# A change to a kernel

A Trainium2 kernel in Tile. Each change is traced through the code before it is run; then its result is given, and at the end why.

## The inputs

From the reference program:

~~~python
kernel_name = 'mk_xattn_seq_d2_seqx_r4_242e9b'
~~~

The reference program's inputs, by name, type and shape:

~~~text
x: float32 [2, 1024, 256]
ctx_1024: float32 [2, 64, 256]
mask_BxS2_ik0: int32 [2, 64]
L0_xattn_sa_ln_g: float32 [256]
L0_xattn_sa_ln_b: float32 [256]
L0_xattn_sa_in_w: float32 [768, 256]
L0_xattn_sa_in_b: float32 [768]
L0_xattn_sa_out_w: float32 [256, 256]
L0_xattn_sa_out_b: float32 [256]
L0_xattn_ca_q_ln_g: float32 [256]
L0_xattn_ca_q_ln_b: float32 [256]
L0_xattn_ca_kv_ln_g: float32 [256]
L0_xattn_ca_kv_ln_b: float32 [256]
L0_xattn_ca_in_w: float32 [768, 256]
L0_xattn_ca_in_b: float32 [768]
L0_xattn_ca_out_w: float32 [256, 256]
L0_xattn_ca_out_b: float32 [256]
L0_xattn_moe_ln_g: float32 [256]
L0_xattn_moe_ln_b: float32 [256]
L0_xattn_router_w: float32 [8, 256]
L0_xattn_router_b: float32 [8]
L0_xattn_e_fc1_w: float32 [8, 1024, 256]
L0_xattn_e_fc1_b: float32 [8, 1024]
L0_xattn_e_fc2_w: float32 [8, 256, 1024]
L0_xattn_e_fc2_b: float32 [8, 256]
L1_xattn_ln0_w: float32 [256]
L1_xattn_ln0_b: float32 [256]
L1_xattn_qkv_w: float32 [768, 256]
L1_xattn_sa_proj_w: float32 [256, 256]
L1_xattn_ln1_w: float32 [256]
L1_xattn_ln1_b: float32 [256]
L1_xattn_q_w: float32 [256, 256]
L1_xattn_k_w: float32 [256, 256]
L1_xattn_v_w: float32 [256, 256]
L1_xattn_ca_proj_w: float32 [256, 256]
L1_xattn_ln2_w: float32 [256]
L1_xattn_ln2_b: float32 [256]
L1_xattn_fc1_w: float32 [1024, 256]
L1_xattn_fc1_b: float32 [1024]
L1_xattn_fc2_w: float32 [256, 1024]
L1_xattn_fc2_b: float32 [256]
~~~

## The kernel

This version passes the check below. Parts that the changes do not touch are left out, as marked.

~~~python
from contextlib import ExitStack
import concourse.bass as bass
import concourse.tile as tile
from concourse import mybir
from concourse.masks import make_identity
from concourse._compat import with_exitstack
F32 = mybir.dt.float32
I32 = mybir.dt.int32
U32 = mybir.dt.uint32
AF = mybir.ActivationFunctionType
ALU = mybir.AluOpType
AX = mybir.AxisListType
PSUM = bass.MemoryType.PSUM
ENG = mybir.EngineType
P = 128
B, S, D, H, DH = 2, 1024, 256, 16, 16
SK = 64
E, DFF = 8, 1024
NT = B * S // P
TB = S // P
HP = H * 32
# ... lines 22 to 27 stand in the diff
NSLOT = 2 * B * S // 256 + E - 1
NMORE = NSLOT - E
PART = B * S
NROWS = 18 * 1024
M_TOK, M_E0, M_G0, M_G1 = range(4)
WIDE = D + 4
LNS = ["sa", "cq", "ckv", "moe", "ln0", "ln1", "ln2"]
C_LN = {n: 4 * i for i, n in enumerate(LNS)}
C_Q = [28 + 8 * i for i in range(4)]
C_K = [32 + 8 * i for i in range(4)]
# ... lines 38 to 44 left out
C_RB = 131
C_VB = 132
NCOL = 137
R_SEL = 0
NROW = 128
W_O, W_V, W_Q, W_K = 0, 512, 1024, 1536
NSELF = 2048
X_Q, NCROSS = 512, 1536
X_K, X_V, NCTX = 0, 1024, 1536
# ... lines 54 to 62 stand in the diff
    def add(self, steps, cost, **k):
        self.tasks.append(Task(steps, cost, **k))
    def advance(self, t, cell=0):
        cost = next(t.steps, None)
# ... lines 67 to 73 stand in the diff
        return cost
    def step(self, cell):
        while True:
            able = [t for t in self.tasks if t.first <= cell and self.made.issuperset(t.after)]
# ... lines 78 to 84 stand in the diff
        for t in sorted(self.tasks, key=lambda t: t.last):
            cost += max(0.0, t.left)
            most = max(most, cost / max(1, t.last - cell))
        return most
    def until(self, mark):
        for t in [t for t in self.tasks if t.mark == mark]:
            for m in t.after:
                self.until(m)
# ... lines 93 to 104 stand in the diff
    tc: tile.TileContext,
    x_in: bass.AP,
    ctx_in: bass.AP,
    mask_in: bass.AP,
# ... lines 109 to 118 left out
):
    nc = tc.nc
    const = ctx.enter_context(tc.tile_pool(name="const", bufs=1))
    wpool = ctx.enter_context(tc.tile_pool(name="wpool", bufs=1))
    small = ctx.enter_context(tc.tile_pool(name="small", bufs=2))
    psum = ctx.enter_context(tc.tile_pool(name="psum", bufs=1, space=PSUM))
    ctx.enter_context(
# ... lines 126 to 128 left out
    free = list(range(8))
    def bank():
        i = free.pop(0)
        return i, banks[:, i, :]
# ... lines 133 to 135 left out
    cols = const.tile([P, NCOL], F32, name="cols")
# ... lines 137 to 141 left out
        of, n, tag = (cross_w, NCROSS, "wc") if i % 2 else (self_w, NSELF, "ws")
# ... lines 143 to 145 left out
    nc.sync.dma_start(out=cols, in_=cols_in)
    load_x(1)
    load_attention(0)
    obs = [small.tile([P, D], F32, tag="xn", name=f"ob{i}", bufs=6) for i in range(2)]
# ... lines 150 to 155 left out
    mask_i = const.tile([1, B * SK], I32, name="mask_i")
    nc.sync.dma_start(out=mask_i, in_=mask_in)
    rw = const.tile([P, 2, E], F32, name="rw")
    nc.sync.dma_start(out=rw, in_=router_w)
    tri = const.tile([P, P], F32, name="tri")
    nc.sync.dma_start(out=tri, in_=tri_in)
    ident = const.tile([P, P], F32, name="ident")
    make_identity(nc, ident)
# ... lines 164 to 167 left out
    spread = [const.tile([P, 4, P], F32, name=f"spread{i}") for i in range(2)]
    spread_c = const.tile([P, 4, P], F32, name="spread_c")
    for t in (*spread, spread_c):
# ... lines 171 to 175 left out
    mask_f = const.tile([1, B * SK], F32, name="mask_f")
    bias_out = [const.tile([P, D], F32, name=f"bias_out{i}") for i in range(2)]
    kbd = const.tile([P, 4, B, 4 * SK], F32, name="kbd")
    vbd = const.tile([P, B, H // 2, 64], F32, name="vbd")
    nc.gpsimd.memset(kbd, 0.0)
    nc.gpsimd.memset(vbd, 0.0)
    for u in range(2):
        half = slice(SK * u, SK * (u + 1))
# ... lines 184 to 206 stand in the diff
            xns.append(xn)
        return xns
    def turned(xns):
        i, tp = bank()
        tp = tp.rearrange("p (k n) -> p k n", k=2)
        for n, xn in enumerate(xns):
            for k in range(2):
                nc.tensor.transpose(tp[:, k, n * P : (n + 1) * P], xn[:, k * P : (k + 1) * P], ident)
        return i, tp
    def affine(dst, i, tp, ln):
        c = C_LN[ln]
        for k in range(2):
            nc.scalar.activation(
                dst[:, k, :], tp[:, k, :], AF.Identity,
# ... lines 221 to 237 stand in the diff
    def add_bias(first, nt, bias):
        for t0 in range(first, first + nt, 2):
            xb = x_sb[:, t0 : t0 + 2, :]
            nc.gpsimd.tensor_tensor(xb, xb, bias.unsqueeze(1).to_broadcast([P, 2, D]), ALU.add)
    def project_task(src, w, first, t0, n):
        i, p = bank()
        p = p.rearrange("p (c d) -> p c d", d=D)
        for c in range(n):
            for k in range(2):
                nc.tensor.matmul(
                    p[:, c, :],
                    lhsT=src[:, k, (t0 + c) * P : (t0 + c + 1) * P],
# ... lines 250 to 253 left out
        xb = x_sb[:, first : first + n, :]
        nc.vector.tensor_tensor(xb, xb, p[:, :n, :], ALU.add)
        free.append(i)
        yield 2.0
    def fold_bias(i):
        w = weights[i]
        vbc = small.tile([P, 2, P], F32, tag="xn", name=f"vbc{i}", bufs=6)
        c = C_VB + 2 * i
        nc.vector.tensor_copy(vbc, cols[:, c : c + 2].unsqueeze(2).to_broadcast([P, 2, P]))
        n, pb = bank()
# ... lines 264 to 274 left out
    def compact(o, dst, sm, at):
        for j in range(4):
            nc.sync.dma_start(
                out=dst[at + DH * j : at + DH * (j + 1), :], in_=o[32 * j : 32 * j + DH, :]
# ... lines 279 to 291 left out
    def divide(dst, by):
        nc.gpsimd.tensor_tensor(dst, dst, by, ALU.mult)
    def self_attention(layer, tail, extra, when_ready):
        att = 2 * layer
        w = weights[att]
        names = f"s{layer}"
        opool = tail.enter_context(tc.tile_pool(name=f"opool{layer}", bufs=2))
        vpool = tail.enter_context(tc.tile_pool(name=f"vpool{layer}", bufs=2))
        pools = ExitStack()
        qpool = pools.enter_context(tc.tile_pool(name=f"qpool{layer}", bufs=1, side="right"))
        KS = [qpool.tile([P, S], F32, name=f"KS{layer}{i}") for i in range(NK)]
        QS = [qpool.tile([P, 512], F32, name=f"QS{layer}{i}") for i in range(4)]
        for i in range(NK):
            nc.gpsimd.tensor_copy(KS[i], cols[:, C_ONE : C_ONE + 1].to_broadcast([P, S]))
            if i < 4:
                nc.gpsimd.memset(QS[i], 0.0)
        stream, later = Stream(), {}
        def at_cell(cell, go):
            later.setdefault(cell, []).append(go)
        extra(stream, vpool, at_cell)
        ncell = 64 * B
        xT, V, ot, sums, acc = {}, {}, {}, {}, {}
        QB, mx = {}, {}
        exps = {}
        now = [-99]
        def norm(b):
            xT[b] = vpool.tile([P, 2, S], F32, tag="xT", name=f"xT_{names}{b}", bufs=1)
            yield from norm_task(
                b * TB, TB, "sa" if layer == 0 else "ln0", xT[b], f"{names}{b}"
            )
            if layer == 0:
# ... lines 323 to 325 left out
        def values(b):
            V[b] = vpool.tile([P, TB, H, VW], F32, tag="v", name=f"v_{names}{b}")
            nc.gpsimd.memset(V[b].rearrange("p c h d -> p (c h) d")[:, :, DH:], 1.0)
            for c0 in range(0, TB, 2):
                i, p = bank()
                p = p.rearrange("p (c d) -> p c d", d=D)
                for n in range(2):
                    for k in range(2):
                        nc.tensor.matmul(
                            p[:, n, :],
                            lhsT=xT[b][:, k, (c0 + n) * P : (c0 + n + 1) * P],
# ... lines 337 to 344 left out
                free.append(i)
                yield 2.0
        def project_heads(b, pair, blks, at, bias, tag):
            stage = qpool.tile(
                [P, 512 * len(blks)], F32, tag=tag, name=f"{tag}_{names}{b}{pair}{blks[0]}"
            )
            for n, blk in enumerate(blks):
                i, p = bank()
                for k in range(2):
                    nc.tensor.matmul(
                        p,
                        lhsT=w[:, at + k * D + pair * P : at + k * D + (pair + 1) * P],
                        rhs=xT[b][:, k, blk * 512 : (blk + 1) * 512],
# ... lines 358 to 360 left out
                nc.scalar.activation(
                    stage[:, 512 * n : 512 * (n + 1)], p, AF.Identity,
                    bias=cols[:, bias + pair : bias + pair + 1],
                )
                free.append(i)
                yield stage
        def spread_head(dst, stage, j, queue):
            queue.dma_start(
                out=dst[32 * (j % 4) : 32 * (j % 4) + DH, :], in_=stage[DH * j : DH * (j + 1), :]
            )
# ... lines 371 to 389 stand in the diff
            for sk in project_heads(0, 0, (0, 1), W_K, C_K[att], "stk"):
                pass
            for j in range(8):
# ... lines 393 to 395 left out
        def add_heads(h):
            if h == 0:
                stream.add(first_heads(), 5.2, mark=("Q", 0), after=[("norm", 0)])
                return
            b, qh, g = h // 8, h // 4 % 2, h % 4
            last = 8 * h - LEAD - 4
            if qh == 0:
                first = -99 if b == 0 else 8 * (4 + 4 * b + g + 1 - NK) + 10
                stream.add(
                    keys(b, g // 2), 3.6, first=first, last=last, mark=("K", h),
                    after=[("norm", b)],
                )
            stream.add(
                queries(b, qh, g // 2), 1.8, first=8 * (h - 3) if h >= 4 else -99,
                last=last, mark=("Q", h), after=[("norm", b)],
            )
        def need_heads(h):
            if h % 2 == 0:
                if h // 4 % 2 == 0 and h > 0:
                    stream.until(("K", h))
                stream.until(("Q", h))
        def largest(h):
            mxp = spread[h % 2]
            n, mt = bank()
            for i in range(4):
                nc.tensor.transpose(mt[:, i * P : (i + 1) * P], mxp[:, i, :], ident)
            QB[h] = qpool.tile([P, 512], F32, tag="qb", name=f"qb_{names}{h}", bufs=2)
            nc.vector.tensor_tensor(QB[h], QS[h % 4], mt, ALU.subtract)
            free.append(n)
            yield 0.75
        def finish(h, cell):
            b, qh, g = h // 8, h // 4 % 2, h % 4
            if g == 0:
                ot[b, qh] = opool.tile([P, 2, 512], F32, tag="ot", name=f"ot_{names}{b}{qh}")
            if g % 2 == 0:
                sums[g // 2] = small.tile([P, 32], F32, tag="sums", name=f"sums_{names}{h}")
            sm = sums[g // 2]
            dst = ot[b, qh][:, g // 2, :]
            compact(acc.pop(h), dst, sm, 64 * (g % 2))
            if g % 2 == 1:
                by = opool.tile([P, 512], F32, tag="by", name=f"by_{names}{h}", bufs=1)
                made = []
                at_cell(cell + 1, lambda: made.append(invert(sm)))
                at_cell(cell + 2, lambda: spread_out(made[0], by))
                at_cell(cell + 3, lambda: divide(dst, by))
                if g == 3:
                    at_cell(cell + 4, lambda: project(b, qh))
        def project(b, qh):
            def go():
# ... lines 445 to 451 stand in the diff
            K = KS[(4 * b + g) % NK]
            i, sc = bank()
            if kind == "a":
                qc, kh = divmod(n, 2)
                r = slice(32 * j, 32 * j + DH)
                if h not in mx:
                    mx[h] = small.tile([P, 4, 4, 2], F32, tag="mx", name=f"mx_{names}{h}", bufs=3)
# ... lines 459 to 472 left out
            def drain():
                pt = qpool.tile([P, 512], F32, tag="p1", name=f"pt_{names}{cell}{j}", bufs=12)
                nc.scalar.activation(pt, sc, AF.Exp, scale=SCALE)
                exps[cell, j] = pt
            return i, drain
        def slot(parts):
            drains = [score(*p) for p in parts]
            for i, drain in drains[::2] + drains[1::2] if len(parts) == 4 else drains:
                drain()
                free.append(i)
        def product(cell):
            h, kc = divmod(cell, 8)
            b, g = h // 8, h % 4
            if kc == 0:
                stream.until(("values", b))
            n, o = bank()
            for c in (0, 1):
                for j in range(4):
                    nc.tensor.matmul(
                        o[32 * j : 32 * j + VW, :],
                        lhsT=V[b][:, kc + c, 4 * g + j, :],
                        rhs=exps.pop((cell + c, j)),
# ... lines 495 to 504 left out
            free.append(n)
            if kc == TB - 2:
                at_cell(cell + 4, lambda: finish(h, cell + 4))
        folded = [fold_bias(i) for i in range(2)] if layer == 0 else None
        stream.add(norm(0), 4.0, mark=("norm", 0))
        stream.until(("norm", 0))
        add_heads(0)
        need_heads(0)
        stream.add(values(0), 8.0, last=0, mark=("values", 0), after=[("norm", 0)])
# ... lines 514 to 516 left out
        stream.add(norm(1), 4.0, first=30, last=64 - LEAD - 16, mark=("norm", 1))
        for h in range(8, 16, 2):
            add_heads(h)
        stream.add(
            values(1), 8.0, first=34, last=62, mark=("values", 1),
            after=[("norm", 1)] + (["filled"] if layer == 0 else []),
        )
        owed = 0.0
        for cell in range(-LEAD, ncell + 2):
            now[0] = cell
# ... lines 527 to 535 left out
            elif s or a:
                slot(s + a)
            if ahead % 8 == 7 and has_a:
                h = ahead // 8
                nc.vector.tensor_reduce(spread[h % 2][:, :, DH::32], mx.pop(h), AX.X, ALU.max)
                stream.add(largest(h), 0.75, first=cell + 1, last=cell + 2, mark=("QB", h))
            if (cell + 1) % 8 == 0 and 0 <= cell + 1 < ncell:
                stream.until(("QB", (cell + 1) // 8))
            for go in later.pop(cell, []):
                go()
            owed = min(owed, 3.0) + max(stream.pace(cell), 0.0 if has_a and has_b else 2.0)
# ... lines 547 to 550 left out
            elif cell < 0 and cell % 2 == 0:
                continue
            most = 3.0 if cell >= 0 else 4.0
            while owed > 0.6 and most > 0.0:
                cost = stream.step(cell)
                if cost is None:
                    break
                owed -= cost
                most -= cost
        pools.close()
        return stream, later
    def context_load(layer, pool):
        w = pool.tile([P, NCTX], F32, tag="cq", name=f"w_ctx{layer}")
        nc.sync.dma_start(out=w, in_=ctx_w[layer])
        c = pool.tile([P, B, D], F32, tag="cx", name=f"ctx{layer}")
# ... lines 566 to 570 left out
    def context_task(layer, w, c, pool):
        att = 2 * layer + 1
        kv = pool.tile([P, 2, B * P], F32, tag="p1", name=f"kvT{layer}", bufs=4)
# ... lines 574 to 581 stand in the diff
            affine(kv, i, tp, "ckv")
        else:
            i, tp = turned([src(t) for t in range(B)])
            nc.scalar.copy(kv, tp)
            free.append(i)
        yield 1.0
        yield 0.0
        i, pk = bank()
        pk = pk.rearrange("p (g b k) -> p g b k", g=4, b=B)
        for g in range(4):
            for k in range(2):
                nc.tensor.matmul(
                    pk[:, g],
                    lhsT=w[:, X_K + k * HP + g * P : X_K + k * HP + (g + 1) * P],
                    rhs=kv[:, k, :].rearrange("p (b c) -> p b c", b=B)[:, :, :SK],
                    start=(k == 0),
                    stop=(k == 1 and layer == 0),
                )
            if layer == 1:
                nc.tensor.matmul(
                    pk[:, g], lhsT=rows[:, R_SEL : R_SEL + P],
                    rhs=mask_f.rearrange("p (b c) -> p b c", b=B), start=False, stop=True,
# ... lines 604 to 606 left out
        for g in range(4):
            for j in range(4):
                r = slice(32 * j, 32 * j + 32)
                nc.scalar.activation(
                    kbd[r, g, :, SK * j : SK * (j + 1)], pk[r, g], AF.Identity,
                    bias=cols[r, C_K[att] + g : C_K[att] + g + 1],
                )
            yield 0.3
        free.append(i)
        i, pv = bank()
        pv = pv.rearrange("p (b d) -> p b d", b=B)
        for b in range(B):
            for k in range(2):
                nc.tensor.matmul(
                    pv[:, b, :],
                    lhsT=kv[:, k, b * P : (b + 1) * P],
# ... lines 623 to 627 left out
        for u in range(2):
            half = slice(SK * u, SK * (u + 1))
            for b in range(B):
                nc.scalar.copy(
                    vbd[half, b, :, 32 * u : 32 * u + DH],
                    pv[half, b, :].rearrange("p (r v d) -> p r v d", v=2, d=DH)[:, :, u, :],
                )
# ... lines 635 to 650 stand in the diff
            for k in range(2):
                nc.tensor.matmul(
                    p,
                    lhsT=w[:, X_Q + k * HP + g * P : X_Q + k * HP + (g + 1) * P],
                    rhs=xT[:, k, :],
                    start=(k == 0),
                    stop=(k == 1),
                )
            nc.scalar.activation(
                q[:, g, :], p, AF.Identity, bias=cols[:, C_Q[att] + g : C_Q[att] + g + 1]
# ... lines 661 to 667 stand in the diff
                p = p.rearrange("p (g n) -> p g n", g=2)
                for n in range(2):
                    g = 2 * gp + n
# ... lines 671 to 677 left out
                nc.vector.tensor_reduce(
                    mxp[:, t, :].rearrange("p (j r) -> p r j", r=32)[
# ... lines 680 to 682 left out
                    AX.X,
                    ALU.max,
                )
# ... lines 686 to 692 stand in the diff
        mts = pool.tile([P, 512], F32, tag="osb", name=f"mts_{name}", bufs=2)
        nc.scalar.copy(mts, mt)
        free.append(i)
# ... lines 696 to 705 stand in the diff
            got = [bank() for _ in range(2)]
            for r in range(2):
                half = slice(64 * r, 64 * (r + 1))
# ... lines 709 to 715 left out
            for r in range(2):
                pt = pool.tile([P, 512], F32, tag="p1", name=f"pt_{name}{g}{r}", bufs=4)
                nc.scalar.activation(pt, got[r][1], AF.Exp, scale=SCALE)
                free.append(got[r][0])
                pts.append(pt)
            return pts
        def product(g, pts):
            i, o = bank()
# ... lines 724 to 731 left out
            osb = pool.tile([P, 512], F32, tag="osb", name=f"osb_{name}{g}", bufs=2)
            nc.scalar.copy(osb, o)
            free.append(i)
            return lambda: compact(osb, ot[:, g // 2, :], sums[g // 2], 64 * (g % 2))
        todo, made, by = [], {}, {}
        def turn(n, step):
            if step == 0:
                made[n] = invert(sums[n])
            elif step == 1:
                by[n] = pool.tile([P, 512], F32, tag="by", name=f"by_{name}{n}")
                spread_out(made[n], by[n])
            else:
                divide(ot[:, n, :], by[n])
        held = None
        for g in range(5):
            if g < 4:
                pts = scores(g)
            if todo:
                todo.pop(0)()
            if held is not None:
                todo.append(product(*held))
            held = (g, pts)
# ... lines 754 to 770 stand in the diff
    results = tc.dram_tile([2 * B * S + NROWS, D], F32, name="results")
    def apart(group, ins):
        tc.declare_no_dep(ins.ins, group=group, reason="distinct rows")
        tc.add_to_no_dep_group(group, ins.ins)
    def fill(t, n):
        half = t[:, 4 * (n % 2) : 4 * (n % 2) + 4, :]
        if n < 2:
            nc.gpsimd.memset(half[:, :, :], 0.0)
            nc.gpsimd.memset(half[:, :, D + M_E0], -1.0)
            nc.gpsimd.tensor_scalar(
                half[:, :, D + M_TOK], cols[:, C_FILL : C_FILL + 4], 512.0 * n, None, ALU.add
# ... lines 782 to 788 left out
            in_=half.rearrange("p n c -> p (n c)"),
        )
    def dispatch_task(unit, pool):
# ... lines 792 to 835 stand in the diff
        hots = [pool.tile([P, 4, E], F32, tag=f"hot{k}", name=f"hot{k}_{name}") for k in range(2)]
        for k in range(2):
            hot = hots[k]
            nc.vector.tensor_reduce(mx[:, k, :], lg, AX.X, ALU.max)
            nc.vector.tensor_tensor(hot, lg, mx[:, k, :].unsqueeze(2).to_broadcast(shape), ALU.is_equal)
            nc.vector.tensor_tensor(hot, hot, desc_b, ALU.mult)
# ... lines 842 to 848 stand in the diff
                    xd[:, :, D + M_E0], first, -1.0, float(E), ALU.mult, ALU.add
                )
        h0, h1 = [h.rearrange("p t e -> p e t") for h in hots]
        chosen = small.tile([P, E, 4], F32, tag="chosen", name=f"chosen_{name}")
        upto = small.tile([P, E, 4], F32, tag="upto", name=f"upto_{name}")
        before = small.tile([P, E, 4], F32, tag="before", name=f"before_{name}")
# ... lines 855 to 865 left out
            nc.vector.tensor_copy(inside, upto[:, :, 3])
        else:
            nc.vector.tensor_tensor(
# ... lines 869 to 875 stand in the diff
        nc.tensor.matmul(
            pk, lhsT=ones, rhs=before.rearrange("p e t -> p (e t)"), start=False, stop=True
        )
        ga = small.tile([P, 2, 4], F32, tag="ga", name=f"ga_{name}")
        nc.vector.tensor_tensor(ga[:, 1, :], mx[:, 1, :], mx[:, 0, :], ALU.subtract)
        nc.scalar.activation(ga[:, 1, :], ga[:, 1, :], AF.Exp)
        place = small.tile([P, E, 4], F32, tag="place", name=f"place_{name}")
        nc.vector.tensor_tensor(
            place,
            pk.rearrange("p (e t) -> p e t", e=E),
            cols[:, C_BASE : C_BASE + E].unsqueeze(2).to_broadcast([P, E, 4]),
            ALU.add,
        )
        free.append(i)
        nc.vector.tensor_scalar(ga[:, 0, :], ga[:, 1, :], 1.0, None, ALU.add)
        nc.vector.reciprocal(ga[:, 0, :], ga[:, 0, :])
        nc.vector.tensor_copy(xd[:, :, D + M_G0], ga[:, 0, :])
# ... lines 893 to 899 stand in the diff
            nc.vector.tensor_tensor(mine, hots[k], place.rearrange("p e t -> p t e"), ALU.mult)
# ... lines 901 to 907 stand in the diff
                    "sorted",
                    nc.gpsimd.indirect_dma_start(
                        out=sorted_rows[:, :],
# ... lines 911 to 916 left out
    def slots():
        i, pn = bank()
        nc.tensor.matmul(pn[:, :E], lhsT=ones, rhs=inside, start=True, stop=True)
# ... lines 920 to 926 stand in the diff
            cols[:, C_TILE : C_TILE + E].unsqueeze(1).to_broadcast([P, E, E]),
            ALU.is_gt,
        )
        nt = small.tile([P, E], F32, tag="ntl", name="ntl")
# ... lines 931 to 937 stand in the diff
            over, number.unsqueeze(2).to_broadcast(shape), upto.unsqueeze(1).to_broadcast(shape), ALU.is_ge
        )
        who = const.tile([P, NMORE], F32, name="who")
        nc.vector.tensor_reduce(who, over, AX.X, ALU.add)
        si = const.tile([P, 2, NMORE], I32, name="si")
        row = const.tile([P, NMORE], F32, name="row")
        nc.vector.tensor_scalar(row, who, float(E - 1), None, ALU.min)
        nc.vector.tensor_copy(si[:, 0, :], row)
        nc.vector.tensor_tensor(over, over, nt.unsqueeze(1).to_broadcast(shape), ALU.mult)
        nc.vector.tensor_reduce(row, over, AX.X, ALU.add)
# ... lines 948 to 956 left out
    def mixture(slotw, early):
        load_attention(2)
        pools = ExitStack()
        epool = pools.enter_context(tc.tile_pool(name="epool", bufs=2))
        rows_of, w_of = {}, dict(enumerate(early))
        si = who = None
        def number(i, s, low, top):
            return nc.values_load(
# ... lines 965 to 968 left out
                skip_runtime_bounds_check_because="made from counts that add up to 4096",
# ... lines 970 to 973 left out
        def load_rows(s):
            xs = epool.tile([P, 2, WIDE], F32, tag="xs", name=f"xs_{s}", bufs=3)
# ... lines 976 to 980 left out
        def turn(s):
            xs = rows_of.pop(s)
            i, tp = bank()
            tp = tp.rearrange("p (k n) -> p k n", k=2)
            for k in range(2):
                for h in range(2):
                    nc.tensor.transpose(
                        tp[:, k, h * P : (h + 1) * P], xs[:, h, k * P : (k + 1) * P], ident
                    )
            xT = epool.tile([P, 2, 256], F32, tag="xsT", name=f"xsT_{s}")
            affine(xT, i, tp, "moe")
            other = small.tile([P, 2], F32, tag="other", name=f"other_{s}")
# ... lines 993 to 996 left out
            to = small.tile([P, 2], U32, tag="to", name=f"to_{s}", bufs=4)
            tof = small.tile([P, 2], F32, tag="tof", name=f"tof_{s}")
            nc.vector.scalar_tensor_tensor(
                tof, other, float(B * S), xs[:, :, D + M_TOK], ALU.mult, ALU.add
            )
            nc.vector.tensor_copy(to, tof)
            gate = small.tile([P, 2], F32, tag="gate", name=f"gate_{s}", bufs=4)
# ... lines 1004 to 1006 left out
            return xT, to, gate
        def first(s, xT, between):
            w = w_of[s]
            h1 = epool.tile([P, 8, 256], F32, tag="h1", name=f"h1_s{s}")
            for f0 in range(0, 8, 2):
                i, ph = bank()
# ... lines 1013 to 1061 left out
        held = None
        for s in range(NSLOT):
            xT, to, gate = turned
            nxt = {}
            def between():
                if s + 1 < NSLOT:
                    nxt["t"] = turn(s + 1)
            h1 = first(s, xT, between)
            if s == 0:
                si, who = slots()
            if held is not None:
                second(*held)
# ... lines 1074 to 1077 left out
            held = (s, h1, to, gate)
            turned = nxt.get("t")
        second(*held)
        ys = []
        for blk in range(4):
            for k in range(2):
                y = epool.tile([P, 4, D], F32, tag="y", name=f"y_{blk}{k}", bufs=8)
                r = k * B * S + blk * 512
# ... lines 1086 to 1088 left out
                ys.append(y)
        for blk in range(4):
            xb = x_sb[:, 4 * blk : 4 * blk + 4, :]
            for k in range(2):
                nc.vector.tensor_tensor(xb, xb, ys[2 * blk + k], ALU.add)
        pools.close()
    def forward_norm(blk, hT, w2):
        yield from norm_task(4 * blk, 4, "ln2", hT, f"f{blk}")
        add_bias(4 * blk, 4, w2[:, W_B2 - W_2 : W_B2 - W_2 + D])
    def forward_task(blk, hT, w1, w2, pool):
        name = f"f{blk}"
        h1 = pool.tile([P, 8, 512], F32, tag="fh", name=f"h1_{name}")
        for f in range(8):
            i, ph = bank()
            for k in range(2):
                at = W_1 + k * DFF + f * P
                nc.tensor.matmul(
                    ph, lhsT=w1[:, at : at + P], rhs=hT[:, k, :], start=(k == 0), stop=(k == 1)
                )
            at = W_B1 - W_2 + f
            nc.scalar.activation(h1[:, f, :], ph, AF.Gelu, bias=w2[:, at : at + 1])
            free.append(i)
            yield 1.72
        for t0 in range(0, 4, 2):
            i, py = bank()
            py = py.rearrange("p (h d) -> p h d", d=D)
            for n in range(2):
                t = t0 + n
                for f in range(8):
                    nc.tensor.matmul(
                        py[:, n, :],
                        lhsT=h1[:, f, t * P : (t + 1) * P],
                        rhs=w2[:, f * D : (f + 1) * D],
# ... lines 1122 to 1126 left out
            at = 4 * blk + t0
            nc.vector.tensor_tensor(x_sb[:, at : at + 2, :], x_sb[:, at : at + 2, :], py, ALU.add)
            free.append(i)
            nc.sync.dma_start(out=out_view[:, at : at + 2, :], in_=x_sb[:, at : at + 2, :])
            yield 2.0
    def prepare(folded):
        nc.vector.tensor_copy(mask_f, mask_i)
        nc.vector.tensor_scalar(mask_f, mask_f, -1.0, 40000.0, ALU.add, ALU.mult)
        nc.vector.tensor_scalar(desc, cols[:, C_IOTA : C_IOTA + E], -1.0, float(E), ALU.mult, ALU.add)
# ... lines 1136 to 1141 stand in the diff
        w, c = context_load(layer, cpool)
        made = []
        def extra(stream, vpool, at_cell):
            if layer == 0:
# ... lines 1146 to 1148 left out
                    at_cell(n - 6, lambda n=n: fill(t, n))
                at_cell(nfill - 6, lambda: stream.made.add("filled"))
            else:
                at_cell(104, lambda: made.extend(forward_weights(vpool)))
# ... lines 1153 to 1166 stand in the diff
    def forward_weights(pool):
        w1 = pool.tile([P, W_2], F32, tag="xT", name="w_ff1", bufs=1)
        nc.sync.dma_start(out=w1, in_=ff_w[E, :, :W_2])
# ... lines 1170 to 1190 stand in the diff
    with ExitStack() as tail:
        stream, later, made = block(1, tail)
        w1, w2 = made
        fpool = tail.enter_context(tc.tile_pool(name="fpool", bufs=1, side="right"))
# ... lines 1195 to 1207 stand in the diff
    l0 = {k[len("L0_xattn_") :]: v for k, v in a.items() if k.startswith("L0_xattn_")}
    l1 = {k[len("L1_xattn_") :]: v for k, v in a.items() if k.startswith("L1_xattn_")}
    f32 = np.float32
    def heads_out(w):
# ... lines 1212 to 1251 left out
    cols = np.zeros((P, NCOL), f32)
    lns = {
        "sa": (l0["sa_ln_g"], l0["sa_ln_b"]),
        "cq": (l0["ca_q_ln_g"], l0["ca_q_ln_b"]),
        "ckv": (l0["ca_kv_ln_g"], l0["ca_kv_ln_b"]),
        "moe": (l0["moe_ln_g"], l0["moe_ln_b"]),
        "ln0": (l1["ln0_w"], l1["ln0_b"]),
        "ln1": (l1["ln1_w"], l1["ln1_b"]),
        "ln2": (l1["ln2_w"], l1["ln2_b"]),
    }
    for n, (g, b) in lns.items():
        cols[:, C_LN[n] : C_LN[n] + 2] = g.reshape(2, P).T
        cols[:, C_LN[n] + 2 : C_LN[n] + 4] = b.reshape(2, P).T
    def head_columns(bias, places):
        t = np.zeros((4, 4, 32), f32)
        if bias is not None:
            t[..., :DH] = bias.reshape(4, 4, DH)
# ... lines 1269 to 1274 left out
    cols[:, C_Q[0] : C_Q[0] + 2] = s_b[0].reshape(2, P).T
    cols[:, C_K[0] : C_K[0] + 2] = s_b[1].reshape(2, P).T
    for i, q, k in ((1, c_b[0], c_b[1]), (3, None, None)):
        cols[:, C_Q[i] : C_Q[i] + 4] = head_columns(q, lambda g: [DH + 4] if i == 3 else [])
        cols[:, C_K[i] : C_K[i] + 4] = head_columns(k, lambda g: [DH + g])
    cols[:, C_ONE] = np.arange(P) % 32 == DH
    cols[:, C_VB : C_VB + 2] = s_b[2].reshape(2, P).T
    cols[:, C_VB + 2 : C_VB + 4] = c_b[2].reshape(2, P).T
    cols[:, C_IOTA : C_IOTA + E] = np.arange(E, dtype=f32)
    cols[:, C_BASE : C_BASE + E] = PART * np.arange(E, dtype=f32)
    cols[:, C_TOK : C_TOK + NT] = P * np.arange(NT)[None, :] + np.arange(P)[:, None]
    cols[:, C_FILL : C_FILL + 4] = B * S + 4 * np.arange(P)[:, None] + np.arange(4)[None, :]
# ... lines 1287 to 1328 left out
~~~

## The check

Each version is built for the chip and then run in the instruction-level simulator with its race detector on. The run must end, and the outputs must be finite and agree with the reference within bounds. A version can fail by a data race, a semaphore race, a deadlock, NaN or inf, wrong values, a read of memory that it has not written, or a refusal by the build. The simulator fills memory that was never written with NaN and refuses most reads of bytes that still belong to an earlier tile. Tile gives a tile its slot at its first write; tiles of one tag take their slots in the order in which the code first writes them, while other ready work may be reordered; a deadlock over slots is found when the kernel is built.

## Change 1, to the kernel above

~~~diff
--- before.py
+++ after.py
@@ -22,6 +22,8 @@
 SCALE = 0.25
 EPS = 1e-5
 LEAD = 10
+CELL = 2.9
+DUE = [[100, 150, 190, 999], [68, 102, 136, 999]]
 VW = 20
 NK = 5
 NPAIR = 2 * 2 * B * 2 * 2
@@ -54,9 +56,9 @@
 W_1, W_2, W_B2, W_B1 = 0, 2048, 4096, 4352
 NFF = 4360
 class Task:
-    def __init__(self, steps, cost, first=-99, last=9999, mark=None, after=()):
+    def __init__(self, steps, cost, first=-99, last=9999, mark=None, after=(), rank=0):
         self.steps, self.left, self.first, self.last = steps, cost, first, last
-        self.mark, self.after = mark, after
+        self.mark, self.after, self.rank = mark, after, rank
 class Stream:
     def __init__(self):
         self.tasks, self.made = [], set()
@@ -67,7 +69,7 @@
         if cost is None:
             self.tasks.remove(t)
             self.made.add(t.mark)
-        elif cost == 0.0:
+        elif cost <= 0.0:
             t.first = max(t.first, cell + 1)
         else:
             t.left -= cost
@@ -78,7 +80,7 @@
             if not able:
                 return None
             cost = self.advance(min(able, key=lambda t: t.last), cell)
-            if cost:
+            if cost and cost > 0.0:
                 return cost
     def pace(self, cell):
         most, cost = 0.0, 0.0
@@ -93,12 +95,24 @@
             while t in self.tasks:
                 self.advance(t)
         assert mark in self.made, mark
-    def finish(self):
-        while self.tasks:
-            able = [t for t in self.tasks if self.made.issuperset(t.after)]
-            assert able
-            for t in able:
-                self.advance(t)
+    def rest(self, later, cell, mark=None):
+        now, ready = 0.0, {}
+        while (self.tasks or later) and (mark is None or mark not in self.made):
+            for c in sorted(later):
+                if (c - cell) * CELL <= now:
+                    for go in later.pop(c):
+                        go()
+            tasks = [t for t in self.tasks if self.made.issuperset(t.after)]
+            able = [t for t in tasks if ready.get(t, 0.0) <= now]
+            if able:
+                t = max(able, key=lambda t: (t.rank, -t.last))
+                cost = self.advance(t)
+                if cost is not None:
+                    now += max(0.0, cost)
+                    ready[t] = now - min(0.0, cost)
+            else:
+                now = min([ready[t] for t in tasks] + [(c - cell) * CELL for c in later])
+        return now
 @with_exitstack
 def two_blocks(
     ctx: ExitStack,
@@ -184,23 +198,24 @@
         nc.gpsimd.memset(
             vbd[half].rearrange("p b r c -> p (b r) c")[:, :, 32 * u + DH : 32 * u + 32], 1.0
         )
-    def statistics(src, nt, tag):
-        st = small.tile([P, 8, 6], F32, tag="st", name=f"st_{tag}", bufs=4)
-        mv = small.tile([P, 8, 2], F32, tag="mv", name=f"mv_{tag}", bufs=6)
-        rs = small.tile([P, 8], F32, tag="rs", name=f"rs_{tag}", bufs=6)
+    def statistics(src, nt, tag, pool=small):
+        st = pool.tile([P, 8, 6], F32, tag="st", name=f"st_{tag}", bufs=4)
+        mv = pool.tile([P, 8, 2], F32, tag="mv", name=f"mv_{tag}", bufs=6)
+        rs = pool.tile([P, 8], F32, tag="rs", name=f"rs_{tag}", bufs=6)
         for t in range(nt):
             nc.vector.bn_stats(st[:, t, :], src(t))
             nc.vector.bn_aggr(mv[:, t, :], st[:, t, :])
             if t % 2 == 1:
-                yield mv, rs
+                yield -1.2
         nc.scalar.activation(rs[:, :nt], mv[:, :nt, 1], AF.Sqrt, bias=eps)
         nc.vector.reciprocal(rs[:, :nt], rs[:, :nt])
-        yield mv, rs
-    def center(src, pair, held, tag):
+        yield -1.6
+        return mv, rs
+    def center(src, pair, held, tag, pool=small):
         mv, rs = held
         xns = []
         for t in pair:
-            xn = small.tile([P, D], F32, tag="xn", name=f"xn_{tag}{t}", bufs=6)
+            xn = pool.tile([P, D], F32, tag="xn", name=f"xn_{tag}{t}", bufs=6)
             nc.vector.tensor_scalar(
                 xn, src(t), mv[:, t, 0:1], rs[:, t : t + 1], ALU.subtract, ALU.mult
             )
@@ -221,17 +236,16 @@
                 bias=cols[:, c + 2 + k : c + 3 + k], scale=cols[:, c + k : c + k + 1],
             )
         free.append(i)
-    def norm_task(first, nt, ln, dst, tag):
+    def norm_task(first, nt, ln, dst, tag, pool=small):
         def src(t):
             return x_sb[:, first + t, :]
-        for held in statistics(src, nt, tag):
-            yield 0.0
-        nxt = center(src, (0, 1), held, tag)
+        held = yield from statistics(src, nt, tag, pool)
+        nxt = center(src, (0, 1), held, tag, pool)
         for t0 in range(0, nt, 2):
-            yield 0.0
+            yield -1.0
             xns, nxt = nxt, None
             if t0 + 2 < nt:
-                nxt = center(src, (t0 + 2, t0 + 3), held, tag)
+                nxt = center(src, (t0 + 2, t0 + 3), held, tag, pool)
             i, tp = turned(xns)
             affine(dst[:, :, t0 * P : (t0 + 2) * P], i, tp, ln)
             yield 1.0
@@ -371,19 +385,19 @@
         def keys(b, pair):
             for stage in project_heads(b, pair, (0, 1), W_K, C_K[att], "stk"):
                 yield 1.72
-            yield 0.0
+            yield -1.0
             for j in range(8):
                 spread_head(KS[(4 * b + 2 * pair + j // 4) % NK], stage, j, nc.sync)
                 if j == 3:
-                    yield 0.0
+                    yield -2.0
         def queries(b, qh, pair):
             for stage in project_heads(b, pair, (qh,), W_Q, C_Q[att], "stq"):
                 yield 1.72
-            yield 0.0
+            yield -1.0
             for j in range(8):
                 spread_head(QS[2 * pair + j // 4], stage, j, nc.sync)
                 if j == 3:
-                    yield 0.0
+                    yield -2.0
         def first_heads():
             for sq in project_heads(0, 0, (0,), W_Q, C_Q[att], "stq"):
                 pass
@@ -445,7 +459,7 @@
                 for t0 in range(0, 4, 2):
                     yield from project_task(ot[b, qh], w, b * TB + 4 * qh + t0, t0, 2)
                 when_ready(b, qh, stream, now[0])
-            stream.add(go(), 4.0, last=now[0] + 4)
+            stream.add(go(), 4.0, last=now[0] + 4, rank=2 * b + qh)
         def score(kind, cell, j):
             h, n = divmod(cell, 8)
             b, g = h // 8, h % 4
@@ -574,8 +588,7 @@
         def src(t):
             return c[:, t, :]
         if layer == 0:
-            for held in statistics(src, B, "kv"):
-                yield 0.0
+            held = yield from statistics(src, B, "kv")
             xns = center(src, range(B), held, "kv")
             yield 0.0
             i, tp = turned(xns)
@@ -635,16 +648,16 @@
         free.append(i)
         yield 0.5
     CROSS = 30.0
-    def cross_task(layer, b, qh, pool):
+    def cross_task(layer, b, qh, pool, alone):
         att = 2 * layer + 1
         w = weights[att]
         first = b * TB + 4 * qh
         name = f"c{layer}{b}{qh}"
         xT = pool.tile([P, 2, 512], F32, tag="cx", name=f"xT_{name}")
-        yield from norm_task(first, 4, "cq" if layer == 0 else "ln1", xT, name)
+        yield from norm_task(first, 4, "cq" if layer == 0 else "ln1", xT, name, small if alone else pool)
         if layer == 0:
             add_bias(first, 4, bias_out[1])
-        yield 0.0
+        yield -1.4
         q = pool.tile([P, 4, 512], F32, tag="cq", name=f"q_{name}")
         for g in range(4):
             i, p = bank()
@@ -661,7 +674,7 @@
             )
             free.append(i)
             yield 1.72
-        mxp = spread_c
+        mxp = spread_c if alone else spread[0]
         for gp in range(2):
             for t in range(4):
                 i, p = bank()
@@ -686,7 +699,7 @@
                 free.append(i)
                 if t % 2 == 1:
                     yield 2.0
-        yield 0.0
+        yield -1.5
         i, mt = bank()
         for t in range(4):
             nc.tensor.transpose(mt[:, t * P : (t + 1) * P], mxp[:, t, :], ident)
@@ -696,10 +709,10 @@
         for g in range(4):
             nc.gpsimd.tensor_tensor(q[:, g, :], q[:, g, :], mts, ALU.subtract)
         yield 1.0
-        yield 0.0
+        yield -2.6
         ot = pool.tile([P, 2, 512], F32, tag="cx", name=f"ot_{name}")
         sums = [
-            small.tile([P, 32], F32, tag="sumc", name=f"sums_{name}{n}") for n in range(2)
+            pool.tile([P, 32], F32, tag="sumc", name=f"sums_{name}{n}", bufs=2) for n in range(2)
         ]
         def scores(g):
             pts = []
@@ -754,17 +767,17 @@
             yield 2.1
         todo.pop(0)()
         turn(0, 0)
-        yield 0.0
+        yield -2.4
         turn(0, 1)
-        yield 0.0
+        yield -2.4
         turn(1, 0)
         divide(ot[:, 0, :], by[0])
-        yield 0.0
+        yield -2.4
         turn(1, 1)
-        yield 0.0
+        yield -2.6
         divide(ot[:, 1, :], by[1])
         for t0 in range(0, 4, 2):
-            yield 0.0
+            yield -1.4
             yield from project_task(ot, w, first + t0, t0, 2)
     inside = const.tile([P, E], F32, name="inside")
     sorted_rows = tc.dram_tile([NROWS, WIDE], F32, name="sorted_rows")
@@ -792,44 +805,38 @@
         name = f"m{unit}"
         def src(t):
             return x_sb[:, 4 * unit + t, :]
-        for held in statistics(src, 4, name):
-            yield 0.0
-        mv, rs = held
+        mv, rs = yield from statistics(src, 4, name)
         xd = pool.tile([P, 4, WIDE], F32, tag="dx", name=f"xd_{name}")
         for t in range(4):
             nc.vector.tensor_scalar(
                 xd[:, t, :D], src(t), mv[:, t, 0:1], rs[:, t : t + 1], ALU.subtract, ALU.mult
             )
         lg = small.tile([P, 4, E], F32, tag="lg", name=f"lg_{name}")
+        yield -1.8
+        hT = pool.tile([P, 2, 512], F32, tag="dh", name=f"hT_{name}")
         for t0 in range(0, 4, 2):
-            yield 0.0
             i, tp = turned([xd[:, t0 + n, :D] for n in range(2)])
-            hT = pool.tile([P, 2, 256], F32, tag="dh", name=f"hT_{name}{t0}")
-            affine(hT, i, tp, "moe")
-            yield 1.0
-            yield 0.0
-            i, pl = bank()
-            for k in range(2):
-                nc.tensor.matmul(
-                    pl[:E, :256], lhsT=rw[:, k, :], rhs=hT[:, k, :], start=(k == 0), stop=(k == 1)
-                )
-            lT = pool.tile([P, 256], F32, tag="dl", name=f"lT_{name}{t0}")
-            nc.scalar.activation(
-                lT[:E, :], pl[:E, :256], AF.Identity, bias=cols[:E, C_RB : C_RB + 1]
-            )
-            free.append(i)
-            yield 1.0
-            yield 0.0
-            i, pt = bank()
-            for n in range(2):
-                nc.tensor.transpose(
-                    pt[:, n * E : (n + 1) * E], lT[:E, n * P : (n + 1) * P], ident[:E, :E]
-                )
-            nc.vector.tensor_copy(
-                lg[:, t0 : t0 + 2, :].rearrange("p t e -> p (t e)"), pt[:, : 2 * E]
-            )
-            free.append(i)
-            yield 0.5
+            affine(hT[:, :, t0 * P : (t0 + 2) * P], i, tp, "moe")
+        yield 2.0
+        yield -1.8
+        i, pl = bank()
+        for k in range(2):
+            nc.tensor.matmul(
+                pl[:E, :], lhsT=rw[:, k, :], rhs=hT[:, k, :], start=(k == 0), stop=(k == 1)
+            )
+        lT = pool.tile([P, 512], F32, tag="dh", name=f"lT_{name}")
+        nc.scalar.activation(lT[:E, :], pl[:E, :], AF.Identity, bias=cols[:E, C_RB : C_RB + 1])
+        free.append(i)
+        yield 0.9
+        yield -1.0
+        i, pt = bank()
+        for n in range(4):
+            nc.tensor.transpose(
+                pt[:, n * E : (n + 1) * E], lT[:E, n * P : (n + 1) * P], ident[:E, :E]
+            )
+        nc.vector.tensor_copy(lg.rearrange("p t e -> p (t e)"), pt[:, : 4 * E])
+        free.append(i)
+        yield 0.5
         shape = [P, 4, E]
         desc_b = desc.unsqueeze(1).to_broadcast(shape)
         mx = small.tile([P, 2, 4], F32, tag="mx2", name=f"mx2_{name}")
@@ -842,7 +849,7 @@
             first = small.tile([P, 4], F32, tag="first", name=f"first_{name}{k}")
             nc.vector.tensor_reduce(first, hot, AX.X, ALU.max)
             nc.vector.tensor_tensor(hot, desc_b, first.unsqueeze(2).to_broadcast(shape), ALU.is_equal)
-            yield 0.0
+            yield -1.0
             if k == 0:
                 nc.vector.scalar_tensor_tensor(lg, hot, -3.0e38, lg, ALU.mult, ALU.add)
                 nc.vector.tensor_scalar(
@@ -869,7 +876,7 @@
                 before, before, inside.unsqueeze(2).to_broadcast([P, E, 4]), ALU.add
             )
             nc.vector.tensor_tensor(inside, inside, upto[:, :, 3], ALU.add)
-        yield 0.0
+        yield -1.2
         i, pk = bank()
         pk = pk[:, : E * 4]
         nc.tensor.matmul(pk, lhsT=tri, rhs=chosen.rearrange("p e t -> p (e t)"), start=True, stop=False)
@@ -893,7 +900,7 @@
         nc.vector.tensor_tensor(xd[:, :, D + M_G1], ga[:, 1, :], ga[:, 0, :], ALU.mult)
         nc.vector.tensor_copy(xd[:, :, D + M_TOK], cols[:, C_TOK + 4 * unit : C_TOK + 4 * unit + 4])
         yield 0.6
-        yield 0.0
+        yield -1.5
         at = small.tile([P, 2, 4], U32, tag="at", name=f"at_{name}")
         for k in range(2):
             mine = small.tile([P, 4, E], F32, tag="mine", name=f"mine_{name}{k}")
@@ -901,7 +908,7 @@
             atf = small.tile([P, 4], F32, tag="atf", name=f"atf_{name}{k}")
             nc.vector.tensor_reduce(atf, mine, AX.X, ALU.add)
             nc.vector.tensor_copy(at[:, k, :], atf)
-            yield 0.0
+            yield -0.5
         for t in range(4):
             for k in range(2):
                 apart(
@@ -920,7 +927,7 @@
         count = small.tile([P, E], F32, tag="count", name="count")
         nc.vector.tensor_copy(count, pn[:, :E])
         free.append(i)
-        has = small.tile([P, E, E], F32, tag="has", name="has")
+        has = small.tile([P, E, E], F32, tag="xn", name="has", bufs=6)
         nc.vector.tensor_tensor(
             has,
             count.unsqueeze(2).to_broadcast([P, E, E]),
@@ -931,7 +938,7 @@
         nc.vector.tensor_reduce(nt, has, AX.X, ALU.add)
         upto = small.tile([P, E], F32, tag="ntu", name="ntu")
         nc.vector.tensor_tensor_scan(upto, ones[:, :E], nt, 0.0, ALU.mult, ALU.add)
-        over = small.tile([P, NMORE, E], F32, tag="over", name="over", bufs=1)
+        over = small.tile([P, NMORE, E], F32, tag="xn", name="over", bufs=6)
         shape = [P, NMORE, E]
         number = cols[:, C_SLOT : C_SLOT + NMORE]
         nc.vector.tensor_tensor(
@@ -1136,6 +1143,7 @@
         for i, (n, pb) in enumerate(folded):
             nc.vector.tensor_copy(bias_out[i], pb)
             free.append(n)
+    lastpool = ExitStack()
     def block(layer, tail):
         cpool = tail.enter_context(tc.tile_pool(name=f"cpool{layer}", bufs=1))
         dpool = tail.enter_context(tc.tile_pool(name=f"dpool{layer}", bufs=1))
@@ -1153,14 +1161,21 @@
             stream.add(context_task(layer, w, c, cpool), 9.0, last=30, mark="context")
         def when_ready(b, qh, stream, cell):
             n = 2 * b + qh
+            pool, after = cpool, ["context"]
+            if layer == 0 and n == 3:
+                pool = lastpool.enter_context(
+                    tc.tile_pool(name="lastpool", bufs=1, side="right")
+                )
+            elif n > 0:
+                after = [("cross", n - 1)]
             stream.add(
-                cross_task(layer, b, qh, cpool), CROSS, first=cell + 1, last=cell + 34,
-                mark=("cross", n), after=[("cross", n - 1) if n > 0 else "context"],
+                cross_task(layer, b, qh, pool, pool is cpool), CROSS, first=cell + 1, last=DUE[layer][n],
+                mark=("cross", n), after=after, rank=n,
             )
             if layer == 0:
                 stream.add(
-                    dispatch_task(n, dpool), 7.0, last=cell + 40, mark=("dispatch", n),
-                    after=[("cross", n), "filled"],
+                    dispatch_task(n, dpool), 7.0, last=DUE[layer][n] + 6, mark=("dispatch", n),
+                    after=[("cross", n), "filled"] + ([("dispatch", n - 1)] if n else []), rank=n,
                 )
         stream, later = self_attention(layer, tail, extra, when_ready)
         return stream, later, made
@@ -1170,21 +1185,14 @@
         w2 = pool.tile([P, NFF - W_2], F32, tag="v", name="w_ff2")
         nc.sync.dma_start(out=w2, in_=ff_w[E, :, W_2:])
         return w1, w2
-    def rest(stream, later):
-        cell = 64 * B + 2
-        while later:
-            for go in later.pop(cell, []):
-                go()
-            for n in range(2):
-                stream.step(cell)
-            cell += 1
-        stream.finish()
     with ExitStack() as outer:
         tail = ExitStack()
         stream, later, _ = block(0, tail)
+        stream.rest(later, 64 * B + 2, ("cross", 3))
+        lastpool.close()
         slotw = outer.enter_context(tc.tile_pool(name="slotw", bufs=3, side="right"))
         early = [expert_weights(slotw, s, s) for s in range(2)]
-        rest(stream, later)
+        stream.rest(later, 64 * B + 2)
         tail.close()
         mixture(slotw, early)
     load_attention(3)
@@ -1195,13 +1203,14 @@
         for blk in range(4):
             hT = fpool.tile([P, 2, 512], F32, tag="fx", name=f"hT_f{blk}", bufs=4)
             stream.add(
-                forward_norm(blk, hT, w2), 3.0, mark=("ready", blk), after=[("cross", blk)]
+                forward_norm(blk, hT, w2), 3.0, mark=("ready", blk), after=[("cross", blk)],
+                rank=blk,
             )
             stream.add(
                 forward_task(blk, hT, w1, w2, fpool), 28.0, mark=("forward", blk),
-                after=[("ready", blk)] + ([("forward", blk - 1)] if blk else []),
-            )
-        rest(stream, later)
+                after=[("ready", blk)] + ([("forward", blk - 1)] if blk else []), rank=blk,
+            )
+        stream.rest(later, 64 * B + 2)
 def _layout(inputs):
     import numpy as np
     a = {k: np.asarray(v) for k, v in inputs.items()}
~~~

### Trace

1. The hunks in order.
- `CELL`, `DUE` and `Task.rank` are scheduling numbers used while the code is emitted.
- `advance` and `step` accept negative costs as delays.
- `rest` replaces `finish` and the old free function.
- `statistics`, `center` and `norm_task` take a pool; `statistics` now returns `mv, rs`.
- `keys`, `queries` and `project` get delays or a rank.
- `context_task` uses `yield from`.
- `cross_task` gets `alone`; its `sumc` moves from `small` to its pool, and `mxp` may be `spread[0]`.
- `dispatch_task` makes one 512-wide router pass; tags `dh`/`dl` merge into `dh`.
- `has` and `over` move to tag `xn`.
- `lastpool` is opened in `when_ready` for layer 0, n = 3. Dispatches are chained.
- The driver runs `rest` up to `("cross", 3)`, closes `lastpool`, opens `slotw`, then runs `rest` again.

2. Negative costs. In `advance`, `elif cost <= 0.0` moves `t.first` to `cell + 1` and leaves `left` alone. In `step`, -1.0 fails `cost > 0.0`, so the loop picks another task. A None cost also loops on. `until` drives the generator regardless of sign. Nothing is skipped.

3. Can `rest` stall or crash while being emitted? After the cell loop (last cell 129), head 15 has its final product at cell 126, so `finish` sits at 130, with invert, spread, divide and project at 131 to 134. With `cell` = 130 the entry at 130 is due at time 0, and the next at 2.9. `sorted(later)` is a copy, so additions made by `go()` are safe, and `tasks` is a fresh list. If nothing is able, `now` moves to the smallest ready or later time. `min` would be empty only if every task lacked a mark and `later` were empty. In layer 0 the `after` chains are context → cross 0 → 1 → 2, context → cross 3, and dispatch n after cross n, dispatch n-1 and "filled". There is no cycle, and "filled" comes from a cell callback. The second call restarts at time 0 and finds the remaining tasks able once their `after` marks are made. It terminates.

4. Does `lastpool` overlap `qpool`, also `side="right"`? `when_ready(1, 1, ...)` runs at the end of the project task that was put at cell 134, beyond the loop's 129, and `pools.close()` ran before that. So `lastpool` opens on an empty right side. Its size per partition is: cx 4096, cq 8192, p1 8192, osb 4096, by 2048, xn 6144 and statistics and sums under 2 KiB, about 34 KiB. `qpool` took 20480 for KS, 8192 for QS and 24576 for p1 before its other tags, so this fits. `lastpool.close()` precedes the opening of `slotw`, and by then `("cross", 3)` is made, so every instruction of that generator has been emitted.

5. Left-side space. `dpool`: `dh` 2048 plus `dl` 1024 become `dh` 4096, growth 1024. `cpool` gains two 128-byte `sumc`, which `small` loses. `small` also loses `has` (2 × 256) and `over` (15·8·4 = 480). Net growth is about 32 bytes; the full total cannot be formed because many tiles are left out.

6. `mxp = spread[0]` for cross 3. Who else uses it? Even heads write `spread[h % 2][:, :, DH::32]`, and `largest` transposes it. The last even head is 14; its `largest` is forced by `stream.until(("QB", ...))` before head 15's last cells. Cross 3 comes after head 15 is projected, so it overwrites nothing still needed. Cross 2, possibly in flight, uses `spread_c`, so the two tasks do not overwrite each other's maxima.

7. What does cross 3 leave in `spread[0]`? The column index lines are left out, but `head_columns(k, lambda g: [DH + g])` indicates columns DH to DH+3 of each 32. Column DH is rewritten, so the stale self-attention value does not matter. Afterwards DH+1 to DH+3 hold finite maxima. In layer 1, `QB[h] = QS - mt` then has nonzero rows there. Does that change scores? `KS` starts from `cols[:, C_ONE]`, which is `np.arange(P) % 32 == DH`, and `spread_head` writes only rows `32*j : 32*j + DH`. The K rows DH+1 to DH+3 are exactly 0, so finite times 0 adds nothing. Kind "a" uses only `r = slice(32 * j, 32 * j + DH)`. Layer 1 rewrites column DH for every head. The suspicion does not reach a score.

8. Two cross tasks interleaved. `kbd` and `vbd` are only read by them once "context" is made. cx, cq, p1, osb, by, sumc, st, mv, rs and xn are separate, since `pool is cpool` is false for n = 3. No printed yield of `cross_task` lies between `bank()` and its `free.append`; parts of the middle are left out. Within `lastpool`, `xT` and `ot` share the one `cx` slot: `ot` is first written by `compact`, after the query matmuls read `xT`, as data order requires. `by` likewise: `divide(ot[:, 0, :], by[0])` is emitted before `turn(1, 1)` makes `by[1]`.

9. Dispatch with one `dh` slot. `hT` is written in two halves by `affine` and read by matmuls into `pl[:E, :]`, 512 fp32, exactly one bank. The activation writing `lT` needs those matmuls anyway, and they are the last readers of `hT`, so waiting for the slot adds no cycle. The next unit's `hT` waits for this unit's four transposes of `lT[:E, ...]`, emitted earlier because dispatches are chained. Rows beyond E are never read. `pt[:, : 4 * E]` fills in (t, e) order and `lg.rearrange("p t e -> p (t e)")` matches. The running `inside` needs unit 0 first; `[("dispatch", n - 1)]` gives the order 0, 1, 2, 3 even when cross 3 finishes before cross 2.

10. Tag `xn`, six slots. In layer 1 a cross norm and two `ready` norms could each be suspended holding two tiles. The next `center` then needs two more before its own `turned`. Those transposes read tiles already written and do not depend on the new ones; their release frees two slots, and, being on another engine, they may go ahead of the waiting write. `has` and `over` are used in `slots()`, after all layer 0 norms were emitted: two small live tiles, each written before it is read.

11. Rows of `x_sb`. Cross n touches `b * TB + 4 * qh` to +3, so cross 2 and 3 are disjoint. `add_bias` stays between norm and projection in one generator; `dispatch` waits for its cross. In layer 1 cross tasks remain chained, because `layer == 0 and n == 3` is false there, and `forward_norm` follows its own cross.

12. Forecast: no fault is found. The riskiest new access is cross 3's use of `spread[0]`, whose leftovers meet the zero K rows set by `cols[:, C_ONE] = np.arange(P) % 32 == DH`. What remains uncertain is the unseen space total. The version should pass.

Verdict before the run: it passes the check (chance of passing: 85 in 100).

### Result

The version passed the check.

## Why change 1 passed

A near version deadlocked:

~~~text
DeadlockException: Deadlock detected!
Tile sums_c0111_4880 (needed by I-4931, InstDMACopy from kernel.py::294) is waiting for a slot of tag 'sumc' of pool 'small' (bufs=2); all of that tag's slots are held by sums_c0100_4835, sums_c0110_4879.
Tile osb_c0103_4965 (needed by I-4966, InstTensorCopy from kernel.py::746) is waiting for a slot of tag 'osb' of pool 'cpool0' (bufs=2); all of that tag's slots are held by osb_c0101_4876, osb_c0102_4956.
If the tiles on a line above must be live at the same time, raise bufs= for their tag or give some of them another tag.
  line 1334, in kernel: with _tile.TileContext(nc) as tc:
~~~

From that version to this one (the hunks that bear on the fault; 8 others are left out):

~~~diff
--- before.py
+++ after.py
@@ -713,5 +713,5 @@
         ot = pool.tile([P, 2, 512], F32, tag="cx", name=f"ot_{name}")
         sums = [
-            small.tile([P, 32], F32, tag="sumc", name=f"sums_{name}{n}") for n in range(2)
+            pool.tile([P, 32], F32, tag="sumc", name=f"sums_{name}{n}", bufs=2) for n in range(2)
         ]
         def scores(g):
~~~

The place most easily broken is the pair of cross tasks 2 and 3 in layer 0, which the chosen `after` lists let interleave. By the printed order each task keeps both `sums` tiles live together. `compact` for all four head groups is emitted before `turn(0, 0)` runs `invert(sums[0])`, so in the emitted order the last use of `sums[0]` comes after the first write of `sums[1]`.

In the near version these came from `small.tile([P, 32], F32, tag="sumc", ...)`, and the message gives that tag bufs=2. Two tasks can need as many as four slots. `sums_c0100` (task 2) and `sums_c0110` (task 3) each took one, and `sums_c0111`, needed by the DMA I-4931, waits. In the emitted order each holder's last use, in `invert`, comes after the first write of its own task's second tile.

`osb_c0103` then waits behind `osb_c0101` and `osb_c0102`. Likely these are held because their `compact` DMAs are stuck behind the `sumc` wait; the message does not name that link.

This version writes `pool.tile(..., tag="sumc", ..., bufs=2)`. Task 2 uses `cpool`, task 3 `lastpool`, so each has the two slots that it needs. Tasks 0, 1 and 2 share `cpool` but are chained. The rule is a count of live tiles against slots where, as here, each holder's last use stands behind the waiting write in a fixed engine order; it is taken from the code, and the message fits it.

On a chip. No chip run of this version is shown, and a pass in the simulator leaves that open.

The trace in hindsight. The forecast was right. Step 8 decided it: it lists `sumc` among the tags that are separate for the two tasks. It did not count that each task holds two such tiles at once, which is what makes sharing two slots fatal. Step 12 ranked `spread[0]` as the riskiest access, while the near version's run points at `sumc`.



The result settles one doubt for this build: the unseen space total. Step 7 rested partly on left-out column index lines, step 8 on left-out middle lines of `cross_task`, and step 10 on the transposes, on another engine, going ahead of a waiting write.

To carry over. When a change lets two tasks that used to be chained interleave, count for each tag in a pool they still share how many tiles one task holds before its first release, and compare the sum over both tasks with `bufs`.
